# A change to a kernel

A Trainium2 kernel in Tile for eight cores. Each change is traced through the code before it is run; then its result is given, and at the end why.

## The inputs

From the reference program:

~~~python
kernel_name = 'mk_conv_seq_d2_conv_nchw128_4f1c5e'
~~~

The reference program's inputs, by name, type and shape, before any split over the cores:

~~~text
x: bfloat16 [4, 128, 64, 64]
L0_conv_norm_w: bfloat16 [128]
L0_conv_norm_b: bfloat16 [128]
L0_conv_qkv_w: bfloat16 [384, 128]
L0_conv_qkv_b: bfloat16 [384]
L0_conv_proj_w: bfloat16 [128, 128]
L0_conv_proj_b: bfloat16 [128]
L1_conv_w1: bfloat16 [128, 128, 3, 3]
L1_conv_g1: bfloat16 [128]
L1_conv_b1: bfloat16 [128]
L1_conv_w_off: bfloat16 [18, 128, 3, 3]
L1_conv_b_off: bfloat16 [18]
L1_conv_w2: bfloat16 [128, 128, 3, 3]
L1_conv_g2: bfloat16 [128]
L1_conv_b2: bfloat16 [128]
~~~

## The kernel

This version passes the check below.

~~~python
import numpy as np
import ml_dtypes
import concourse.bass as bass
import concourse.tile as tile
from concourse import mybir
from concourse.libnrt import get_dma_mask_from_physical
from concourse.replica_groups import CoreAddress, logical_to_physical_core_id
BF = mybir.dt.bfloat16
F32 = mybir.dt.float32
ACT = mybir.ActivationFunctionType
ALU = mybir.AluOpType
AX = mybir.AxisListType
ET = mybir.EngineType
GROUPS = [list(range(8))]
NARMS = 512
EARLY = 5
SCHEDULE = """
hx00 hy00 PT9:V PT3:V PT4:V hx01 hy01 hy11 hp00 PT12:V PT2:V hp01 G0e:SS PT11:V G0b:SVSS PT7:V PT5:S PT13:V
G0d:SVSS PT6:V PT0:V G0c:VSSS PT1:V PT14:V G0a:SSVV hx11 PT15:V PT10:V s3_2:S s7_2:S s1_1:V s0_1:S s3_0:V
s3_1:S s2_0:S s2_1:V s0_2:S s2_2:S s0_0:V s7_1:S s1_2:V s1_0:S s6_1:V s4_0:S hy10 hp11 hx10 c0_0 s5_0:V s5_2:S
s4_1:V s6_0:S s6_2:S c0_1 hp10 s4_2:S G1c:SVSV s7_0:S s5_1:S c0_2 G1b:SVSV G1e:SV PT8:V G1d:SVSS c1_0 G1a:SVVS
c1_1 c1_2 s10_1:S s13_2:V s14_2:S s8_0:V s11_2:S s9_1:S s8_1:V s9_2:S s10_2:S s11_1:V s9_0:S s15_1:V s10_0:S
s11_0:V s8_2:S s15_0:S s15_2:S s14_1:V s13_1:S s13_0:V s14_0:V fa s12_0:S s12_1:V c2_0 c2_1 s12_2:S c2_2 c3_4
c3_3
"""
def input_shard_spec():
    return {"x": (("core_a", "core_b"), None, None, None)}
def _consts():
    ident = np.eye(128, dtype=np.float32)
    E = np.zeros((128, 176), np.float32)
    E8 = np.zeros((128, 176), np.float32)
    sel = np.zeros((128, 4, 128), np.float32)
    for t in range(4):
        for m in range(32):
            if m < 25:
                E[32 * t + m, 60 + (m // 5) * 14 + m % 5] = 1.0
            k = 7 * t + m - 25
            if m >= 25 and k < 25:
                E8[32 * t + m, 60 + (k // 5) * 14 + k % 5] = 1.0
            for j in range(2):
                for ax in range(2):
                    if m < 25:
                        tap, shift = 4 * j + t, m
                    elif j == 0 and k < 25:
                        tap, shift = 8, k
                    else:
                        tap, shift = None, None
                    for ch in range(4):
                        if tap is None:
                            sel[32 * ch + 18, 2 * j + ax, 32 * t + m] = 5.0
                        else:
                            sel[32 * ch + 9 * ax + tap, 2 * j + ax, 32 * t + m] = 1.0
                            sel[32 * ch + 18, 2 * j + ax, 32 * t + m] = -((shift // 5 if ax == 0 else shift % 5) - 2)
    odd = (np.arange(128) // 32 % 2)[:, None, None]
    sel = np.concatenate([sel * (1 - odd), sel * odd], axis=1)
    cb = np.concatenate([ident, E, E8, sel.reshape(128, 1024)], axis=1).astype(ml_dtypes.bfloat16)
    grp = np.zeros((128, 128), np.float32)
    for g in range(32):
        grp[4 * g:4 * g + 4, 4 * g:4 * g + 4] = 0.25
    one18 = np.zeros((128, 2), np.float32)
    one18[18::32, 0] = 1.0
    pick = np.zeros((128, 3), np.float32)
    pick[0:16:2, 0] = -0.125
    pick[1:16:2, 1] = 0.125
    pick[0:16:2, 2] = 0.125
    cf = np.concatenate([grp * 0.75, one18, ident, pick], axis=1).astype(np.float32)
    pos = np.zeros((2, 32, 2048), np.float32)
    n = np.arange(2048)
    for hh in range(2):
        pos[hh, 18] = 1.0
        pos[hh, 19] = 32 * hh + n // 64
        pos[hh, 20] = n % 64
    seld = np.zeros((32, 18, 128), np.float32)
    p = np.arange(128)
    for t in range(9):
        for ax in range(2):
            seld[9 * ax + t, 2 * t + ax] = 1.0
            seld[19 + ax, 2 * t + ax] = 1.0
            seld[18, 2 * t + ax] = (t % 3 - 1 - p % 64) if ax else (t // 3 - 1 - p // 64)
    mask = np.zeros((2, 128, 2), np.float32)
    mask[1, :, 0] = 1.0
    mask[0, :, 1] = 1.0
    return cb, cf, mask, pos, seld
def kernel(tc, ins, outs):
    nc = tc.nc
    out = outs[0]
    x = ins["x"]
    V, S, T, G = nc.vector, nc.scalar, nc.tensor, nc.gpsimd
    cb_np, cf_np, mask_np, pos_np, seld_np = _consts()
    cb_d = nc.inline_tensor(cb_np, name="constb")
    cf_d = nc.inline_tensor(cf_np, name="constf")
    mk_d = nc.inline_tensor(mask_np, name="constm")
    pos_d = nc.inline_tensor(pos_np, name="constp")
    seld_d = nc.inline_tensor(seld_np, name="consts")
    from contextlib import ExitStack
    es = ExitStack()
    with es:
        P1 = es.enter_context(tc.sbuf_pool(name="persist", bufs=1))
        st_pool = es.enter_context(tc.sbuf_pool(name="small", bufs=1))
        ats = ExitStack()
        AT = ats.enter_context(tc.sbuf_pool(name="attn", bufs=1))
        x2 = x.rearrange("b c h w -> (b c) (h w)")
        mh = P1.tile([128, 1], F32, name="mh")
        V.memset(mh[:], -0.5)
        warm = P1.tile([128, 1], F32, name="warm")
        S.activation(warm[:], mh[:], ACT.Exp)
        xs = AT.tile([128, 4096], BF, name="xs")
        for i in range(4):
            nc.sync.dma_start(out=xs[:, i * 1024:(i + 1) * 1024], in_=x2[:, i * 1024:(i + 1) * 1024])
        cb = P1.tile([128, 1504], BF, name="cb")
        nc.scalar.dma_start(out=cb[:, 0:128], in_=cb_d[:, 0:128])
        wqkv = P1.tile([128, 3, 128], BF, name="wqkv")
        nc.scalar.dma_start(out=wqkv[:], in_=ins["L0_conv_qkv_w"].rearrange("(t d) c -> d t c", t=3))
        cf = P1.tile([128, 261], F32, name="cf")
        nc.scalar.dma_start(out=cf[:], in_=cf_d[:, :])
        wp = P1.tile([128, 128], BF, name="wp")
        nc.scalar.dma_start(out=wp[:], in_=ins["L0_conv_proj_w"][:, :])
        vec = P1.tile([128, 10], BF, name="vec")
        vnames = ["L0_conv_norm_w", "L0_conv_norm_b", None, None, None, "L0_conv_proj_b",
                  "L1_conv_g1", "L1_conv_b1", "L1_conv_g2", "L1_conv_b2"]
        nc.gpsimd.dma_start(out=vec[:, 0:1], in_=ins["L0_conv_norm_w"].rearrange("(c o) -> c o", o=1))
        nc.gpsimd.dma_start(out=vec[:, 1:2], in_=ins["L0_conv_norm_b"].rearrange("(c o) -> c o", o=1))
        nc.gpsimd.dma_start(out=vec[:, 2:5], in_=ins["L0_conv_qkv_b"].rearrange("(t d) -> d t", t=3))
        pid = nc.partition_id()
        h = pid % 2
        partner = nc.s_assert_within(pid + 1 - 2 * h, 0, 7)
        xq = AT.tile([128, 2048], BF, name="xq")
        nc.sync.dma_start(out=xq[:], in_=x2[:, bass.ds(h * 2048, 2048)])
        w1n = AT.tile([128, 128, 9], BF, name="w1n")
        nc.sync.dma_start(out=w1n[:], in_=ins["L1_conv_w1"].rearrange("o c a b -> o c (a b)"))
        w2n = AT.tile([128, 128, 9], BF, name="w2n")
        nc.sync.dma_start(out=w2n[:], in_=ins["L1_conv_w2"].rearrange("o c a b -> o c (a b)"))
        won = AT.tile([18, 128, 9], BF, name="won")
        nc.sync.dma_start(out=won[:], in_=ins["L1_conv_w_off"].rearrange("o c a b -> o c (a b)"))
        nc.sync.dma_start(out=cb[:, 128:1504], in_=cb_d[:, 128:1504])
        for i, n in enumerate(vnames):
            if n and i >= 5:
                nc.sync.dma_start(out=vec[:, i:i + 1], in_=ins[n].rearrange("(c o) -> c o", o=1))
        mk = P1.tile([128, 2], F32, name="mk")
        nc.sync.dma_start(out=mk[:], in_=mk_d[bass.ds(h, 1), :, :].rearrange("o p f -> (o p) f"))
        boff = P1.tile([128, 1], BF, name="boff")
        G.memset(boff[:], 0.0)
        for i in range(4):
            nc.sync.dma_start(out=boff[32 * i:32 * i + 18, :], in_=ins["L1_conv_b_off"].rearrange("(c o) -> c o", o=1))
        ident = cb[:, 0:128]
        Em = cb[:, 128:304]
        Em8 = cb[:, 304:480]
        sel = cb[:, 480:1504].rearrange("p (g j m) -> p g j m", g=2, j=4)
        grp = cf[:, 0:128]
        idf = cf[:, 130:258]
        pick = cf[0:16, 258:261]
        def smalls(n, f=1, dt=F32, p=128):
            return st_pool.tile([p, f], dt, name=n)
        xT = AT.tile([128, 32, 130], BF, name="xT")
        G.memset(xT[:, :, 128:130], 1.0)
        one = P1.tile([128, 1], F32, name="one")
        G.memset(one[:], 1.0)
        yp = P1.tile([128, 34, 66], BF, name="yp")
        G.memset(yp[:], 0.0)
        o1 = P1.tile([128, 38, 70], BF, name="o1")
        G.memset(o1[:], 0.0)
        w1T = P1.tile([128, 9, 128], BF, name="w1T")
        w2T = P1.tile([128, 9, 128], BF, name="w2T")
        woT = P1.tile([128, 9, 32], BF, name="woT")
        G.memset(woT[:], 0.0)
        qq = AT.tile([128, 2048], BF, name="qq")
        Wf = P1.tile([128, 128], BF, name="Wf")
        fb = P1.tile([128, 1], F32, name="fb")
        EPS = 1e-5
        ybnd = P1.tile([128, 2, 64], BF, name="ybnd")
        yrcv = P1.tile([128, 8, 2, 64], BF, name="yrcv")
        z1 = AT.tile([128, 32, 64], BF, name="z1")
        pay = AT.tile([128, 384], BF, name="pay")
        rcv = AT.tile([128, 8, 384], BF, name="rcv")
        hal = AT.tile([128, 2, 192], BF, name="hal")
        bn1 = smalls("bn1", 30)
        def dummies(n, pool, name):
            pd = pool.tile([128, 512], F32, name=name)
            for _ in range(n):
                T.matmul(pd[:], ident, xs[:, 0:512], start=True, stop=True)
        def bn_moments(tag, bns, st=None):
            mv = smalls(tag + "mv", 2)
            if st is None:
                st = smalls(tag + "st", 3)
            V.bn_aggr(mv[:], bns[:])
            V.tensor_scalar(mv[:, 1:2], mv[:, 1:2], EPS, None, ALU.add)
            V.tensor_copy(st[:, 0:1], mv[:, 0:1])
            V.tensor_scalar(st[:, 2:3], mv[:, 0:1], -0.125, None, ALU.mult)
            V.scalar_tensor_tensor(st[:, 1:2], mv[:, 0:1], mv[:, 0:1], mv[:, 1:2], ALU.mult, ALU.add)
            alls = st_pool.tile([128, 8, st.shape[1]], F32, name=tag + "all")
            return st, alls
        def bn_affine(tag, alls, gcol, bcol):
            sm = smalls(tag + "sm", alls.shape[2])
            V.tensor_reduce(sm[:], alls[:].rearrange("p r f -> p f r"), axis=AX.X, op=ALU.add)
            nm = sm[:, 2:3]
            nv = smalls(tag + "nv")
            V.scalar_tensor_tensor(nv[:], sm[:, 0:1], nm, sm[:, 1:2], ALU.mult, ALU.add)
            rr = smalls(tag + "rr")
            G.tensor_tensor(rr[:], nv[:], mh[:], ALU.pow)
            aa = smalls(tag + "aa")
            V.tensor_tensor(aa[:], rr[:], vecf[:, gcol:gcol + 1], ALU.mult)
            bb = smalls(tag + "bb")
            V.scalar_tensor_tensor(bb[:], nm, aa[:], vecf[:, bcol:bcol + 1], ALU.mult, ALU.add)
            return aa, bb, sm
        with tc.psum_pool(name="ps", bufs=4) as psS, tc.psum_pool(name="pacc", bufs=2) as psA, \
                tc.sbuf_pool(name="pT", bufs=4) as pTp, tc.sbuf_pool(name="ox", bufs=2) as oxp, \
                tc.manual_schedule(engines={ET.PE, ET.Activation, ET.DVE}):
            vecf = P1.tile([128, 10], F32, name="vecf")
            def tokens(g):
                pt = psS.tile([128, 8, 128], BF, name="ps")
                for i in range(8):
                    kt = g * 8 + i
                    T.transpose(pt[:, i, :], xs[:, kt * 128:(kt + 1) * 128], ident)
                return lambda eng: eng(xT[:, g * 8:(g + 1) * 8, 0:128], pt[:])
            def conv_weights(k):
                wn, wT, m = ((w1n, w1T, 128), (w2n, w2T, 128), (won, woT, 18))[k // 3]
                t0 = 3 * (k % 3)
                pt = psS.tile([128, 3, 128], BF, name="ps")
                for t in range(3):
                    T.transpose(pt[:, t, 0:m], wn[:, :, t0 + t], ident[0:m, 0:m])
                return lambda eng: eng(wT[:, t0:t0 + 3, 0:m], pt[:, :, 0:m])
            bn = smalls("bn", 36)
            sums = smalls("sums", 4)
            junk = AT.tile([128, 512], BF, name="junk")
            dv, av = 0, 0
            for i in range(8):
                sl = xs[:, i * 512:(i + 1) * 512]
                if i in (1, 3):
                    S.activation(junk[:], sl, ACT.Copy, accum_out=sums[:, av:av + 1])
                    S.activation(junk[:], sl, ACT.Square, accum_out=sums[:, 2 + av:3 + av])
                    av += 1
                else:
                    V.bn_stats(bn[:, dv * 6:(dv + 1) * 6], sl)
                    dv += 1
            ev = tokens(0)
            setup = psA.tile([128, 2, 512], F32, name="acc")
            pA = setup[:, 0, :].rearrange("p (a b) -> p a b", a=4)
            gp = setup[:, 1, :]
            T.matmul(pA[:, 0, :], wqkv[:, 0, :], wqkv[:, 1, :], start=True, stop=True)
            pw = psS.tile([128, 128], BF, name="ps")
            T.transpose(pw[:], wp[:], ident)
            ev1 = tokens(1)
            ev(S.copy)
            At = smalls("At", 128, BF)
            S.mul(At[:], pA[:, 0, :], -1.0)
            wpT = smalls("wpT", 128, BF)
            S.copy(wpT[:], pw[:])
            T.matmul(pA[:, 1, :], wqkv[:, 2, :], wpT[:], start=True, stop=True)
            Wpv = smalls("Wpv", 128, BF)
            S.mul(Wpv[:], pA[:, 1, :], -1.0)
            ev1(S.copy)
            ev2 = tokens(2)
            dummies(2, psS, "ps")
            mv = smalls("mv", 2)
            s3 = smalls("s3", 2)
            V.tensor_reduce(s3[:], sums[:].rearrange("p (a b) -> p a b", a=2), axis=AX.X, op=ALU.add)
            V.bn_aggr(mv[:], bn[:])
            ms = smalls("ms", 3)
            V.tensor_scalar(s3[:], s3[:], 1.0 / 3072.0, None, ALU.mult)
            V.tensor_scalar(s3[:, 1:2], s3[:, 1:2], EPS / 0.75, None, ALU.add)
            V.tensor_tensor(ms[:, 0:1], mv[:, 0:1], s3[:, 0:1], ALU.add)
            V.tensor_tensor(s3[:, 1:2], mv[:, 1:2], s3[:, 1:2], ALU.add)
            V.scalar_tensor_tensor(ms[:, 1:2], mv[:, 0:1], mv[:, 0:1], s3[:, 1:2], ALU.mult, ALU.add)
            V.tensor_scalar(ms[:, 2:3], ms[:, 0:1], -1.0, None, ALU.mult)
            T.matmul(gp[:, 0:3], grp, ms[:], start=True, stop=True)
            gs = smalls("gs", 3)
            V.tensor_copy(gs[:], gp[:, 0:3])
            nv = smalls("nv")
            V.scalar_tensor_tensor(nv[:], gs[:, 0:1], gs[:, 2:3], gs[:, 1:2], ALU.mult, ALU.add)
            rs = smalls("rs")
            G.tensor_tensor(rs[:], nv[:], mh[:], ALU.pow)
            V.tensor_copy(vecf[:, 0:5], vec[:, 0:5])
            a0 = smalls("a0")
            V.tensor_tensor(a0[:], rs[:], vecf[:, 0:1], ALU.mult)
            Ata = smalls("Ata", 128, BF)
            V.tensor_scalar(Ata[:], pA[:, 0, :], a0[:], None, ALU.mult)
            nb0 = smalls("nb0", 1, BF)
            V.scalar_tensor_tensor(nb0[:], gs[:, 0:1], a0[:], vecf[:, 1:2], ALU.mult, ALU.subtract)
            a0s = smalls("a0s")
            V.tensor_scalar(a0s[:], a0[:], 128.0 ** -0.5, None, ALU.mult)
            for k in range(5):
                conv_weights(k)(S.copy)
            def queries(i):
                pQ = psS.tile([128, 512], F32, name="ps")
                T.matmul(pQ[:], Ata[:], xq[:, i * 512:(i + 1) * 512], start=True, stop=True)
                return lambda: V.tensor_scalar(qq[:, i * 512:(i + 1) * 512], pQ[:], a0s[:], qb[:], ALU.mult, ALU.add)
            q0 = queries(0)
            T.matmul(gp[:, 3:4], At[:], nb0[:], start=True, stop=False)
            T.matmul(gp[:, 3:4], wqkv[:, 1, :], vec[:, 2:3], start=False, stop=True)
            dummies(5, psS, "ps")
            qb = smalls("qb")
            V.tensor_scalar(qb[:], gp[:, 3:4], a0s[:], None, ALU.mult)
            q0()
            ev2(V.tensor_copy)
            ORDER = (0, 3, 2, 1)
            pTs, accs, post = {}, {}, {}
            def s_step(i):
                kt, q0 = i % 32, ORDER[i // 32] * 512
                ps = psS.tile([128, 512], F32, name="ps")
                T.matmul(ps[:], xs[:, kt * 128:(kt + 1) * 128], qq[:, q0:q0 + 512], start=True, stop=True)
                pT = pTp.tile([128, 512], BF, name="pT")
                S.activation(pT[:], ps[:], ACT.Exp)
                pTs[i] = pT
            def av_step(i):
                kt, n = i % 32, i // 32
                if kt == 0:
                    accs[n] = psA.tile([128, 2, 512], F32, name="acc")
                for qt in range(4):
                    T.matmul(accs[n][:, qt // 2, (qt % 2) * 129:(qt % 2) * 129 + 129],
                             pTs[i][:, qt * 128:(qt + 1) * 128], xT[:, kt, 0:129],
                             start=(kt == 0 and qt % 2 == 0), stop=(kt == 31), skip_group_check=True)
            rcs = smalls("rcs", 16)
            def normalise(n):
                acc = accs[n]
                rc = rcs[:, 4 * n:4 * n + 4]
                ox = oxp.tile([128, 4, 128], BF, name="ox")
                for qt in range(4):
                    c0 = (qt % 2) * 129
                    V.reciprocal(rc[:, qt:qt + 1], acc[:, qt // 2, c0 + 128:c0 + 129])
                for qt in range(4):
                    c0 = (qt % 2) * 129
                    if n == 3 and qt % 2:
                        S.activation(ox[:, qt, :], acc[:, qt // 2, c0:c0 + 128], ACT.Copy, scale=rc[:, qt:qt + 1])
                    else:
                        V.tensor_scalar(ox[:, qt, :], acc[:, qt // 2, c0:c0 + 128], rc[:, qt:qt + 1], None, ALU.mult)
                post[n] = ox
            def untoken(n):
                po = psS.tile([128, 512], BF, name="ps")
                for qt in range(4):
                    T.transpose(po[:, qt * 128:(qt + 1) * 128], post[n][:, qt, :], ident)
                oxT = oxp.tile([128, 512], BF, name="oxT")
                V.tensor_copy(oxT[:], po[:])
                post[n] = oxT
            def project(n):
                qi = ORDER[n]
                pj = psS.tile([128, 512], F32, name="ps")
                T.matmul(pj[:], Wf[:], post[n][:], start=True, stop=True)
                yv = yp[:, 1 + 8 * qi:9 + 8 * qi, 1:65]
                V.scalar_tensor_tensor(yv, pj[:].rearrange("p (r c) -> p r c", c=64), fb[:],
                                       xq[:, qi * 512:(qi + 1) * 512].rearrange("p (r c) -> p r c", c=64), ALU.add, ALU.add)
            def weights_f():
                V.tensor_scalar(Wf[:], pA[:, 1, :], a0[:], None, ALU.mult)
                V.tensor_copy(vecf[:, 5:10], vec[:, 5:10])
                for g in (6, 8):
                    V.tensor_scalar(vecf[:, g:g + 1], vecf[:, g:g + 1], 8.0 ** 0.5, None, ALU.mult)
                T.matmul(gp[:, 4:5], Wpv[:], nb0[:], start=True, stop=False)
                T.matmul(gp[:, 4:5], wpT[:], vec[:, 4:5], start=False, stop=True)
                V.tensor_tensor(fb[:], gp[:, 4:5], vecf[:, 5:6], ALU.add)
            s_step(0)
            s_step(1)
            weights_f()
            for i in range(2, 130):
                if i < 128:
                    s_step(i)
                av_step(i - 2)
                if i == 8:
                    tokens(3)(V.tensor_copy)
                if i in (12, 15, 18):
                    queries({12: 3, 15: 2, 18: 1}[i])()
                if i in (45, 48, 51, 54):
                    conv_weights((i - 45) // 3 + 5)(V.tensor_copy)
                n = (i - 33) // 32
                if n >= 0 and n < 4:
                    k = (i - 33) % 32
                    if k == 0:
                        normalise(n)
                    if n < 3 and k == 5:
                        untoken(n)
                    if n < 3 and k == 8:
                        project(n)
                    if n == 1 and k == 9:
                        V.tensor_copy(ybnd[:, 0, :], yp[:, 1, 1:65])
                        V.tensor_copy(ybnd[:, 1, :], yp[:, 32, 1:65])
                        with tc.collective(replica_groups=GROUPS, shared_outs=[yrcv[:]], sems=1) as cc:
                            inc = cc.remote_dma_broadcast_einops(
                                yrcv[:].rearrange("p r a b -> p r (a b)"), ybnd[:].rearrange("p a b -> p (a b)"),
                                remote_sem=cc.sems[0], repeat="R p f -> S p R f")
                            cc.wait_inc(cc.sems[0], inc, acquire=[yrcv[:]])
                    if n == 2 and k == 20:
                        for (r, e, m) in ((0, 1, 0), (33, 0, 1)):
                            V.tensor_scalar(yp[:, r, 1:65], yrcv[:, bass.ds(partner, 1), e, :].rearrange("p o f -> p (o f)"),
                                            mk[:, m:m + 1], None, ALU.mult)
                        bofff = P1.tile([128, 1], F32, name="bofff")
                        V.tensor_tensor(bofff[:], boff[:], cf[:, 128:129], ALU.add)
            pzs = {(3, None): psA.tile([128, 2, 512], F32, name="acc")}
            def conv1_taps(ch, dxs, first, last, half=None):
                key = (ch, half)
                if first and ch != 3:
                    pzs[key] = psA.tile([128, 2, 512], F32, name="acc") if ch == 0 else psS.tile([128, 512], F32, name="ps")
                nr = 8 if half is None else 4
                row = 8 * ch + (4 if half else 0)
                pz = pzs[key][:, 0, :] if ch in (0, 3) else pzs[key][:, 0:64 * nr]
                for dx in dxs:
                    for dy in range(3):
                        T.matmul(pz, w1T[:, 3 * dx + dy, :], yp[:, row + dx:row + dx + nr, dy:dy + 64],
                                 start=(first and dx == dxs[0] and dy == 0), stop=(last and dx == dxs[-1] and dy == 2))
                if last:
                    n = {3: 0, 0: 1, 2: 2, 1: 3}[ch] + (1 if half else 0)
                    V.bn_stats(bn1[:, n * 6:(n + 1) * 6], pz)
                    S.copy(z1[:, row:row + nr, :], pz.rearrange("p (r c) -> p r c", c=64))
            conv1_taps(3, (0, 1, 2), True, True)
            untoken(3)
            conv1_taps(0, (0, 1), True, False)
            project(3)
            conv1_taps(2, (1, 2), True, False)
            conv1_taps(0, (2,), False, True)
            V.tensor_copy(pay[:, 0:192], z1[:, 0:3, :].rearrange("p a b -> p (a b)"))
            V.tensor_copy(pay[:, 192:384], z1[:, 29:32, :].rearrange("p a b -> p (a b)"))
            conv1_taps(2, (0,), False, True)
            conv1_taps(1, (0, 1, 2), True, True, 0)
            conv1_taps(1, (0, 1, 2), True, True, 1)
            row1, all1 = bn_moments("n1", bn1)
            with tc.collective(replica_groups=GROUPS, shared_outs=[rcv[:], all1[:]], sems=2) as cc:
                inc2 = cc.remote_dma_broadcast_einops(rcv[:], pay[:], remote_sem=cc.sems[1], repeat="R p f -> S p R f")
                inc = cc.remote_dma_broadcast_einops(all1[:], row1[:], remote_sem=cc.sems[0], repeat="R p f -> S p R f")
                cc.wait_inc(cc.sems[0], inc, acquire=[all1[:]])
                cc.wait_inc(cc.sems[1], inc2, acquire=[rcv[:]])
            dummies(6, psS, "ps")
            a1, b1, _ = bn_affine("n1", all1, 6, 7)
            dummies(10, psS, "ps")
            G.tensor_copy(hal[:, 0], rcv[:, bass.ds(partner, 1), 192:384].rearrange("p o f -> p (o f)"))
            G.tensor_copy(hal[:, 1], rcv[:, bass.ds(partner, 1), 0:192].rearrange("p o f -> p (o f)"))
            o1p = P1.tile([128, 8, 38, 14], BF, name="o1p")
            def panels(r0, r1):
                w = o1[:, r0:r1, 0:14]
                src = bass.AP(w.tensor, w.offset, [w.ap[0], [8, 8], [70, r1 - r0], [1, 14]])
                V.tensor_copy(o1p[:, :, r0:r1, :], src)
            NA = 12
            S.activation(o1[:, 3:3 + NA, 3:67], z1[:, 0:NA, :], ACT.Relu, bias=b1[:], scale=a1[:])
            ht = AT.tile([128, 2, 192], BF, name="ht")
            zt = AT.tile([128, 32 - NA, 64], BF, name="zt")
            V.tensor_scalar(zt[:], z1[:, NA:32, :], a1[:], b1[:], ALU.mult, ALU.add)
            V.tensor_scalar(o1[:, 3 + NA:35, 3:67], zt[:], 0.0, None, ALU.max)
            V.tensor_scalar(ht[:], hal[:], a1[:], b1[:], ALU.mult, ALU.add)
            for (r, e) in ((0, 0), (35, 1)):
                V.tensor_scalar(o1[:, r:r + 3, 3:67], ht[:, e, :].rearrange("p (a b) -> p a b", b=64),
                                0.0, mk[:, e:e + 1], ALU.max, ALU.mult)
            panels(0, 14)
            panels(14, 38)
        ats.close()
        AG = es.enter_context(tc.sbuf_pool(name="agp", bufs=1))
        ag = AG.tile([128, 8, 2, 1024], BF, name="ag")
        cvs = ExitStack()
        CV = cvs.enter_context(tc.sbuf_pool(name="cv", bufs=1))
        off = P1.tile([128, 512], BF, name="off")
        PT = CV.tile([112, 128, 128], BF, name="PT")
        wgt = CV.tile([128, 2, 2048], BF, name="wgt")
        Gs = CV.tile([112, 2, 9, 2, 8, 64], BF, name="Gs")
        smp = CV.tile([128, 16, 9, 2, 64], BF, name="smp")
        z2s = CV.tile([128, 2048], F32, name="z2s")
        bn2 = smalls("bn2", 30)
        fin = P1.tile([128, 2, 1024], BF, name="fin")
        engines = []
        def evac(dst, src):
            (V.tensor_copy if engines.pop(0) == "V" else S.copy)(dst, src)
        with tc.psum_pool(name="bk", bufs=7) as bk, tc.psum_pool(name="bk2", bufs=1) as bk2, tc.sbuf_pool(name="hat", bufs=2) as hp, \
                tc.manual_schedule(engines={ET.PE, ET.Activation, ET.DVE}):
            den = smalls("den", 32)
            G.tensor_scalar(den[:, 0:16], rcs[:], 1e25, None, ALU.is_le)
            G.tensor_scalar(den[:, 16:32], rcs[:], 1e-30, None, ALU.is_ge)
            okc = smalls("okc", 2)
            okf = smalls("okf", 1)
            def flags():
                V.tensor_reduce(okc[:, 0:1], lim[:, 0], axis=AX.X, op=ALU.min)
                V.tensor_reduce(okc[:, 1:2], den[:], axis=AX.X, op=ALU.min)
                V.tensor_tensor(okf[:], okc[:, 0:1], okc[:, 1:2], ALU.mult)
                V.tensor_scalar(row2[:, 3:4], okf[:], -1.0, 1.0, ALU.mult, ALU.add)
            row2 = smalls("row2", 4)
            def patches(R):
                pt = bk.tile([112, 8, 128], BF, name="bk")
                for i in range(8):
                    T.transpose(pt[:, i, :], o1p[:, i, 2 * R:2 * R + 8, :].rearrange("p r c -> p (r c)"), ident)
                evac(PT[:, 8 * R:8 * R + 8, :], pt[:])
            hb = {}
            def hat_abs(H, j, ax):
                hb[H, j, ax] = hp.tile([128, 1024], BF, name="hb%d" % ax)
                phs = []
                for _ in range(2):
                    phs.append(bk.tile([128, 512], F32, name="bk"))
                for c in (0, 2, 1, 3):
                    k = slice(64 * (c // 2), 64 * (c // 2) + 64)
                    T.matmul(phs[c // 2][:, (c % 2) * 256:(c % 2) * 256 + 256], sel[k, c % 2, 2 * j + ax, :],
                             off[k, 256 * H:256 * H + 256], start=True, stop=True)
                for i in range(2):
                    S.activation(hb[H, j, ax][:, i * 512:(i + 1) * 512], phs[i][:], ACT.Abs)
            def hat_prod(H, j):
                for ax in range(2):
                    V.tensor_scalar(hb[H, j, ax][:], hb[H, j, ax][:], 1.0, -1.0, ALU.min, ALU.add)
                V.tensor_tensor(wgt[:, j, 1024 * H:1024 * H + 1024], hb[H, j, 0][:], hb[H, j, 1][:], ALU.mult)
            def weights(H, taps, avals):
                pgs = {(t, a): bk.tile([112, 8, 64], F32, name="bk") for a in avals for t in taps}
                for b in range(8):
                    for (t, a), pg in pgs.items():
                        tl = t % 4
                        sh = (a + t // 3) * 14 + b + t % 3
                        rows = slice(0, 128) if t == 8 else slice(32 * tl, 32 * tl + 32)
                        em = Em8 if t == 8 else Em
                        wv = wgt[rows, 0 if t == 8 else t // 4, :].rearrange("p (R a C b) -> p a b R C", a=2, b=8, C=8)
                        T.matmul(pg[:, b, :], em[rows, 60 - sh:60 - sh + 112], wv[:, a, b, 8 * H:8 * H + 8],
                                 start=True, stop=True)
                for (t, a), pg in pgs.items():
                    evac(Gs[:, H, t, a], pg[:])
            def sample(R, c0, nb):
                H = R // 8
                pb = bk.tile([128, 512], F32, name="bk")
                for i in range(nb):
                    blk = R * 8 + c0 + i
                    T.matmul(pb[:, i * 144:(i + 1) * 144], PT[:, blk, :], Gs[:, H, :, :, :, blk - 64 * H],
                             start=True, stop=True)
                evac(smp[:, R, :, :, 8 * c0:8 * (c0 + nb)].rearrange("p t a (i b) -> p (t a) i b", b=8),
                     pb[:, 0:nb * 144].rearrange("p (i ta b) -> p ta i b", i=nb, b=8))
            pzs = {}
            def conv2(ch, t0, t1, half=None):
                key = (ch, half)
                if t0 == 0:
                    pzs[key] = bk.tile([128, 512], F32, name="bk") if ch == 3 else bk2.tile([128, 512], F32, name="bk2")
                nr = 4 if half is None else 2
                r0 = 4 * ch + (2 if half else 0)
                pz = pzs[key][:, 0:128 * nr]
                for t in range(t0, t1):
                    T.matmul(pz.rearrange("p (R f) -> p R f", R=nr), w2T[:, t, :],
                             smp[:, r0:r0 + nr, t].rearrange("p R a c -> p R (a c)"), start=(t == 0), stop=(t == 8))
                if t1 == 9:
                    n = ch + (1 if half else 0)
                    V.bn_stats(bn2[:, n * 6:(n + 1) * 6], pz)
                    S.copy(z2s[:, r0 * 128:(r0 + nr) * 128], pz)
            T4, T8 = (0, 1, 2, 3), (4, 5, 6, 7)
            def step(u):
                u, engs = (u + ":").split(":")[:2]
                engines.extend(engs)
                k, v = u[0], u[1:]
                if k == "P":
                    patches(int(v[1:]))
                elif k == "s":
                    R, c = v.split("_")
                    sample(int(R), 3 * int(c), (3, 3, 2)[int(c)])
                elif k == "h":
                    if v[0] == "p":
                        hat_prod(int(v[1]), int(v[2]))
                    else:
                        hat_abs(int(v[1]), int(v[2]), "xy".index(v[0]))
                elif k == "G":
                    taps, av = {"a": (T4, (0,)), "b": (T4, (1,)), "c": (T8, (0,)), "d": (T8, (1,)), "e": ((8,), (0, 1))}[v[1]]
                    weights(int(v[0]), taps, av)
                elif k == "c":
                    ch, p = int(v[0]), int(v[2])
                    if p < 3:
                        conv2(ch, 3 * p, 3 * p + 3)
                    else:
                        conv2(ch, 0, 9, p - 3)
                elif k == "w":
                    T.matmul(bk.tile([128, 512], F32, name="bk")[:], ident, cb[:, 128:640], start=True, stop=True)
                elif u == "fa":
                    flags()
                else:
                    raise ValueError(u)
                assert not engines
            units = SCHEDULE.split()
            for H in range(2):
                pz = bk.tile([128, 512], F32, name="bk")
                for i in range(9):
                    for c in range(4):
                        dx, dy = ((1, 2, 0) if (H, c) == (0, 0) else (1, 0, 2))[i // 3], i % 3
                        r0 = 2 + 16 * H + 4 * c + dx
                        T.matmul(pz[32 * c:32 * c + 32, 0:256], woT[:, 3 * dx + dy, :], o1[:, r0:r0 + 4, 2 + dy:66 + dy],
                                 start=(i == 0), stop=(i == 8))
                    if H and i == EARLY:
                        step(units.pop(0))
                        step(units.pop(0))
                if H:
                    V.tensor_scalar(off[:, 256:512], pz[:, 0:256], bofff[:], None, ALU.add)
                else:
                    S.activation(off[:, 0:256], pz[:, 0:256], ACT.Identity, bias=bofff[:])
            lim = CV.tile([128, 2, 512], BF, name="lim")
            G.tensor_scalar(lim[:, 0], off[:], 2.0, None, ALU.is_le)
            G.tensor_scalar(lim[:, 1], off[:], -2.0, None, ALU.is_ge)
            G.tensor_tensor(lim[:, 0], lim[:, 0], lim[:, 1], ALU.mult)
            for u in units:
                step(u)
        with tc.psum_pool(name="pst2", bufs=1) as pst, tc.manual_schedule(engines={ET.Activation, ET.DVE}):
            row2, all2 = bn_moments("n2", bn2, row2)
            with tc.collective(replica_groups=GROUPS, shared_outs=[all2[:]], sems=1) as cc:
                inc = cc.remote_dma_broadcast_einops(all2[:], row2[:], remote_sem=cc.sems[0], repeat="R p f -> S p R f")
                cc.wait_inc(cc.sems[0], inc, acquire=[all2[:]])
            a2, b2, sm2 = bn_affine("n2", all2, 8, 9)
            def yc(ch):
                return yp[:, 1 + 8 * ch:9 + 8 * ch, 1:65]
            def zc(ch):
                return z2s[:, ch * 512:(ch + 1) * 512]
            def fc(ch):
                return fin[:, ch // 2, (ch % 2) * 512:(ch % 2) * 512 + 512]
            def rows(ap):
                return ap.rearrange("p (r c) -> p r c", c=64)
            V.scalar_tensor_tensor(rows(zc(0)), rows(zc(0)), a2[:], yc(0), ALU.mult, ALU.add)
            V.tensor_scalar(fc(0), zc(0), b2[:], 0.0, ALU.add, ALU.max)
            for ch in (1, 2, 3):
                S.activation(fc(ch), zc(ch), ACT.Identity, bias=b2[:], scale=a2[:])
                V.tensor_tensor(rows(fc(ch)), rows(fc(ch)), yc(ch), ALU.add)
                V.tensor_scalar(fc(ch), fc(ch), 0.0, None, ALU.max)
            pfl = pst.tile([128, 512], F32, name="pst")
            T.matmul(pfl[0:1, 0:1], sm2[:, 3:4], one[:], start=True, stop=True)
            badi = smalls("badi", 1, mybir.dt.int32, 1)
            V.tensor_copy(badi[:], pfl[0:1, 0:1])
        cvs.close()
        ow = out.rearrange("b c (h r) w -> b h c (r w)", h=2)
        ov = out.rearrange("b c (h q r) w -> b h q c (r w)", h=2, q=2)
        o4 = out.rearrange("b c (h q r) w -> b h q c (r w)", h=2, q=4)
        with tc.collective(replica_groups=GROUPS, shared_outs=[ag[:]], sems=14) as cc:
            for arm in tc.SwitchCoreId([ET.Pool, ET.SP, ET.Activation], n=NARMS):
                r = arm.logical % 8
                first = arm.logical - r
                cores = {k: logical_to_physical_core_id(first + k, arm.pa.node_id) for k in range(8)}
                root = CoreAddress.from_physical(cores[0])
                masks = {k: get_dma_mask_from_physical(cores[k], cores[0]) for k in range(1, 8)}
                if r:
                    for q in range(2):
                        cc.remote_dma(ag[:, r, q], fin[:, q], remote_sem=cc.sems[2 * r - 2 + q], pid=root.pnc,
                                      routing_id=root.rid, dma_engine_mask=masks[r])
                else:
                    for p in range(4):
                        (nc.scalar if p in (0, 3) else nc.sync).dma_start(
                            out=o4[0, 0, p], in_=fin[:, p // 2, (p % 2) * 512:(p % 2) * 512 + 512])
                    cc.wait_entry_barrier(synchronizes=[])
                    for q in range(2):
                        for k in range(1, 8):
                            cc.wait_inc(cc.sems[2 * k - 2 + q], bin(masks[k]).count("1"), acquire=[ag[:, k, q]])
                    for q in range(2):
                        for k in range(1, 8):
                            (nc.sync if bin(masks[k]).count("1") == 16 else nc.scalar).dma_start(
                                out=ov[k // 2, k % 2, q], in_=ag[:, k, q])
        bad = nc.values_load(badi[0:1, 0:1], min_val=0, max_val=65535,
                             skip_runtime_bounds_check_because="a count of flagged rows, used only in a comparison")
        with tc.If(bad > 0, preferred_fallthrough_block=False):
            sl = ExitStack()
            SB = sl.enter_context(tc.sbuf_pool(name="slow", bufs=1))
            W2 = sl.enter_context(tc.sbuf_pool(name="slow2", bufs=2))
            PS = sl.enter_context(tc.psum_pool(name="slowps", bufs=2))
            PA = sl.enter_context(tc.psum_pool(name="slowacc", bufs=2))
            def gather(src):
                with tc.collective(replica_groups=GROUPS, stream="exact", shared_outs=[ag[:]], sems=1) as cc:
                    inc = cc.remote_dma_broadcast_einops(agf, src, remote_sem=cc.sems[0], repeat="R p f -> S p R f")
                    cc.wait_inc(cc.sems[0], inc, acquire=[ag[:]])
            agf = ag[:].rearrange("p r q f -> p r (q f)")
            img = SB.tile([128, 66, 66], BF, name="img")
            win = SB.tile([128, 34, 66], BF, name="win")
            V.memset(img[:], 0.0)
            even = nc.s_assert_within(pid - h, 0, 6)
            def image(half):
                return agf[:, bass.ds(even + half, 1), :].rearrange("p o (r c) -> p (o r) c", c=64)
            xf = SB.tile([128, 4096], BF, name="xf")
            nc.sync.dma_start(out=xf[:], in_=x2[:, :])
            xo = SB.tile([128, 2048], BF, name="xo")
            nc.sync.dma_start(out=xo[:], in_=x2[:, bass.ds(h * 2048, 2048)])
            xt = SB.tile([128, 32, 130], BF, name="xt")
            V.memset(xt[:, :, 128:130], 1.0)
            for kt in range(32):
                pt = PS.tile([128, 128], BF, name="s")
                T.transpose(pt[:], xf[:, kt * 128:(kt + 1) * 128], ident)
                V.tensor_copy(xt[:, kt, 0:128], pt[:])
            qs = SB.tile([128, 2048], BF, name="qs")
            for i in range(4):
                pQ = PS.tile([128, 512], F32, name="s")
                T.matmul(pQ[:], Ata[:], xo[:, i * 512:(i + 1) * 512], start=True, stop=True)
                V.tensor_scalar(qs[:, i * 512:(i + 1) * 512], pQ[:], a0s[:], qb[:], ALU.mult, ALU.add)
            yl = SB.tile([128, 2048], BF, name="yl")
            with tc.For_i(0, 2048, 128) as q0:
                qt = SB.tile([128, 128], BF, name="qt")
                V.tensor_copy(qt[:], qs[:, bass.ds(q0, 128)])
                mx = SB.tile([128, 8], F32, name="mx")
                for kc in range(8):
                    ps = PS.tile([128, 512], F32, name="s")
                    T.matmul(ps[:], qt[:], xf[:, kc * 512:(kc + 1) * 512], start=True, stop=True)
                    V.tensor_reduce(mx[:, kc:kc + 1], ps[:], axis=AX.X, op=ALU.max)
                nm = SB.tile([128, 1], F32, name="nm")
                V.tensor_reduce(nm[:], mx[:], axis=AX.X, op=ALU.max)
                V.tensor_scalar(nm[:], nm[:], -1.0, None, ALU.mult)
                acc = PA.tile([128, 512], F32, name="a")
                for kc in range(8):
                    ps = PS.tile([128, 512], F32, name="s")
                    T.matmul(ps[:], qt[:], xf[:, kc * 512:(kc + 1) * 512], start=True, stop=True)
                    pe = W2.tile([128, 512], BF, name="pe")
                    S.activation(pe[:], ps[:], ACT.Exp, bias=nm[:])
                    for i in range(4):
                        pt = PS.tile([128, 128], BF, name="s")
                        T.transpose(pt[:], pe[:, i * 128:(i + 1) * 128], ident)
                        pT = W2.tile([128, 128], BF, name="pTs")
                        V.tensor_copy(pT[:], pt[:])
                        kt = 4 * kc + i
                        T.matmul(acc[:, 0:129], pT[:], xt[:, kt, 0:129], start=(kt == 0), stop=(kt == 31))
                rc = SB.tile([128, 1], F32, name="rcs")
                V.reciprocal(rc[:], acc[:, 128:129])
                ox = SB.tile([128, 128], BF, name="oxs")
                V.tensor_scalar(ox[:], acc[:, 0:128], rc[:], None, ALU.mult)
                pt = PS.tile([128, 128], BF, name="s")
                T.transpose(pt[:], ox[:], ident)
                oxT = SB.tile([128, 128], BF, name="oxTs")
                V.tensor_copy(oxT[:], pt[:])
                pj = PS.tile([128, 128], F32, name="s")
                T.matmul(pj[:], Wf[:], oxT[:], start=True, stop=True)
                V.scalar_tensor_tensor(yl[:, bass.ds(q0, 128)], pj[:], fb[:], xo[:, bass.ds(q0, 128)], ALU.add, ALU.add)
            def window():
                V.tensor_copy(win[:], img[:, bass.ds(h * 32, 34), :])
            gather(yl[:])
            for half in range(2):
                V.tensor_copy(img[:, 1 + 32 * half:33 + 32 * half, 1:65], image(half))
            window()
            def stats(tag, zs, gcol, bcol):
                bns = SB.tile([128, 24], F32, name=tag + "bns")
                for ch in range(4):
                    V.bn_stats(bns[:, ch * 6:(ch + 1) * 6], zs[:, ch * 512:(ch + 1) * 512])
                row, allr = bn_moments(tag, bns)
                with tc.collective(replica_groups=GROUPS, stream="exact", shared_outs=[allr[:]], sems=1) as cc:
                    inc = cc.remote_dma_broadcast_einops(allr[:], row[:], remote_sem=cc.sems[0], repeat="R p f -> S p R f")
                    cc.wait_inc(cc.sems[0], inc, acquire=[allr[:]])
                return bn_affine(tag, allr, gcol, bcol)[:2]
            zs = SB.tile([128, 2048], F32, name="zs")
            zb = SB.tile([128, 2048], BF, name="zb")
            for ch in range(4):
                pz = PS.tile([128, 512], F32, name="s")
                for t in range(9):
                    T.matmul(pz[:], w1T[:, t, :], win[:, 8 * ch + t // 3:8 * ch + t // 3 + 8, t % 3:t % 3 + 64],
                             start=(t == 0), stop=(t == 8))
                V.tensor_copy(zs[:, ch * 512:(ch + 1) * 512], pz[:])
            a1s, b1s = stats("s1", zs, 6, 7)
            V.tensor_copy(zb[:], zs[:])
            gather(zb[:])
            for half in range(2):
                S.activation(img[:, 1 + 32 * half:33 + 32 * half, 1:65], image(half), ACT.Relu, bias=b1s[:], scale=a1s[:])
            window()
            oT = SB.tile([128, 32, 128], BF, name="oT")
            flat = xf
            V.tensor_copy(flat[:].rearrange("p (r c) -> p r c", c=64), img[:, 1:65, 1:65])
            for kt in range(32):
                pt = PS.tile([128, 128], BF, name="s")
                T.transpose(pt[:], flat[:, kt * 128:(kt + 1) * 128], ident)
                V.tensor_copy(oT[:, kt, :], pt[:])
            rhs = SB.tile([32, 2048], F32, name="rhs")
            nc.sync.dma_start(out=rhs[:], in_=pos_d[bass.ds(h, 1), :, :].rearrange("o p f -> (o p) f"))
            for ch in range(4):
                pz = PS.tile([128, 512], F32, name="s")
                for t in range(9):
                    T.matmul(pz[0:32, :], woT[:, t, :], win[:, 8 * ch + t // 3:8 * ch + t // 3 + 8, t % 3:t % 3 + 64],
                             start=(t == 0), stop=(t == 8))
                V.tensor_scalar(rhs[0:18, ch * 512:(ch + 1) * 512], pz[0:18, :], bofff[0:18, :], None, ALU.add)
            sd = SB.tile([32, 18, 128], F32, name="sd")
            nc.sync.dma_start(out=sd[:], in_=seld_d[:, :, :])
            sm = SB.tile([128, 9 * 2048], BF, name="sm")
            with tc.For_i(0, 9, 1) as t:
                sx = SB.tile([32, 2, 128], F32, name="sx")
                V.tensor_copy(sx[:], sd[:, bass.ds(2 * t, 2), :])
                for ch in range(4):
                    cs = slice(ch * 512, (ch + 1) * 512)
                    pu = PS.tile([128, 512], F32, name="s")
                    T.matmul(pu[:], sx[:, 0, :], rhs[:, cs], start=True, stop=True)
                    ux = SB.tile([128, 512], F32, name="ux")
                    V.tensor_copy(ux[:], pu[:])
                    pu = PS.tile([128, 512], F32, name="s")
                    T.matmul(pu[:], sx[:, 1, :], rhs[:, cs], start=True, stop=True)
                    hy = SB.tile([128, 512], F32, name="hy")
                    S.activation(hy[:], pu[:], ACT.Abs)
                    V.tensor_scalar(hy[:], hy[:], 1.0, -1.0, ALU.min, ALU.add)
                    acc = PA.tile([128, 512], F32, name="a")
                    for kt in range(32):
                        hx = W2.tile([128, 512], F32, name="hx")
                        V.tensor_scalar(hx[:], ux[:], -2.0 * kt, None, ALU.add)
                        S.activation(hx[:], hx[:], ACT.Abs)
                        V.tensor_scalar(hx[:], hx[:], 1.0, -1.0, ALU.min, ALU.add)
                        wt = W2.tile([128, 512], BF, name="wt")
                        V.tensor_tensor(wt[:], hx[:], hy[:], ALU.mult)
                        T.matmul(acc[:], oT[:, kt, :], wt[:], start=(kt == 0), stop=(kt == 31))
                    V.tensor_copy(sm[:, bass.ds(t * 2048 + ch * 512, 512)], acc[:])
            for ch in range(4):
                pz = PS.tile([128, 512], F32, name="s")
                for t in range(9):
                    T.matmul(pz[:], w2T[:, t, :], sm[:, t * 2048 + ch * 512:t * 2048 + ch * 512 + 512],
                             start=(t == 0), stop=(t == 8))
                V.tensor_copy(zs[:, ch * 512:(ch + 1) * 512], pz[:])
            a2s, b2s = stats("s2", zs, 8, 9)
            V.scalar_tensor_tensor(zs[:], zs[:], a2s[:], yl[:], ALU.mult, ALU.add)
            S.activation(zb[:], zs[:], ACT.Relu, bias=b2s[:])
            gather(zb[:])
            for r in range(8):
                nc.sync.dma_start(out=ow[r // 2, r % 2], in_=agf[:, r, :])
            sl.close()
~~~

## The check

Each version is built for the chip and then run in the instruction-level simulator with its race detector on. The run must end, and the outputs must be finite and agree with the reference within bounds. A version can fail by a data race, a semaphore race, a deadlock, NaN or inf, wrong values, a read of memory that it has not written, or a refusal by the build. The simulator fills memory that was never written with NaN and refuses most reads of bytes that still belong to an earlier tile. Tile gives a tile its slot at its first write; tiles of one tag take their slots in the order in which the code first writes them, while other ready work may be reordered; a deadlock over slots is found when the kernel is built. The race detector takes semaphore waits and drains, with what follows from them, as order. Queue order serves between TensorE's matmuls and transposes, except in the row-tile case below; on another engine it does not order a compute instruction's write after an earlier compute instruction's read, whatever the distance. It also counts as data races, when nothing orders them, two engines on one PSUM bank and 32-partition quadrant, reads included; two matmuls from different row tiles of one tiling mode into one bank and quadrant; and two Pool instructions in which different Q7 cores both read or both write the same 16 partitions, the cores being counted from each operand's start partition. A wait on an engine's compute instruction covers its earlier compute instructions. Most reads of SBUF or PSUM bytes last written under another tensor's name are refused, padding included.

## Change 1, to the kernel above

~~~diff
--- before.py
+++ after.py
@@ -15,13 +15,13 @@
 NARMS = 512
 EARLY = 5
 SCHEDULE = """
-hx00 hy00 PT9:V PT3:V PT4:V hx01 hy01 hy11 hp00 PT12:V PT2:V hp01 G0e:SS PT11:V G0b:SVSS PT7:V PT5:S PT13:V
-G0d:SVSS PT6:V PT0:V G0c:VSSS PT1:V PT14:V G0a:SSVV hx11 PT15:V PT10:V s3_2:S s7_2:S s1_1:V s0_1:S s3_0:V
-s3_1:S s2_0:S s2_1:V s0_2:S s2_2:S s0_0:V s7_1:S s1_2:V s1_0:S s6_1:V s4_0:S hy10 hp11 hx10 c0_0 s5_0:V s5_2:S
-s4_1:V s6_0:S s6_2:S c0_1 hp10 s4_2:S G1c:SVSV s7_0:S s5_1:S c0_2 G1b:SVSV G1e:SV PT8:V G1d:SVSS c1_0 G1a:SVVS
-c1_1 c1_2 s10_1:S s13_2:V s14_2:S s8_0:V s11_2:S s9_1:S s8_1:V s9_2:S s10_2:S s11_1:V s9_0:S s15_1:V s10_0:S
-s11_0:V s8_2:S s15_0:S s15_2:S s14_1:V s13_1:S s13_0:V s14_0:V fa s12_0:S s12_1:V c2_0 c2_1 s12_2:S c2_2 c3_4
-c3_3
+hx00 hy00 PT1:V hy01 hy10 hp00 PT9:V PT10:V PT0:V hx01 hx11 PT5:V PT3:V hp01 hy11 G0e:SS G0a:VSVS PT4:V PT13:S
+PT8:V G0d:SVSS PT2:V PT6:V G0c:SVSS PT7:V PT15:V G0b:VSSV hx10 PT12:V PT14:V s0_0:S s0_2:V s3_0:S s3_1:S
+s1_0:V s3_2:S s4_2:S s1_2:V s4_0:V s0_1:S s1_1:S s2_0:V s7_2:S s7_1:V s2_1:S s2_2:S s6_1:S s5_1:S hp11 s6_0:S
+s4_1:V s5_2:S PT11:V s7_0:S s5_0:S hp10 c0_0 G1d:SVSS c0_1 G1c:SVSS c0_2 s6_2:V G1e:SV G1b:SVSV c1_0 G1a:SVSV
+c1_1 c1_2 s15_2:S s13_1:V s13_2:S s11_1:S s8_1:V s14_1:S s9_1:V s12_0:S s9_2:V s10_2:S s11_2:V s10_0:S s15_1:V
+s10_1:S s14_2:V s11_0:S s15_0:S s14_0:V s9_0:S s8_0:S s12_1:S s12_2:S s13_0:V s8_2:V c3_4 c2_0 c2_1 c2_2 c3_3
+fa
 """
 def input_shard_spec():
     return {"x": (("core_a", "core_b"), None, None, None)}
@@ -420,11 +420,11 @@
             dummies(10, psS, "ps")
             G.tensor_copy(hal[:, 0], rcv[:, bass.ds(partner, 1), 192:384].rearrange("p o f -> p (o f)"))
             G.tensor_copy(hal[:, 1], rcv[:, bass.ds(partner, 1), 0:192].rearrange("p o f -> p (o f)"))
-            o1p = P1.tile([128, 8, 38, 14], BF, name="o1p")
-            def panels(r0, r1):
-                w = o1[:, r0:r1, 0:14]
-                src = bass.AP(w.tensor, w.offset, [w.ap[0], [8, 8], [70, r1 - r0], [1, 14]])
-                V.tensor_copy(o1p[:, :, r0:r1, :], src)
+            o1p = P1.tile([128, 2, 8, 22, 14], BF, name="o1p")
+            def panels(H):
+                w = o1[:, 16 * H:16 * H + 22, 0:14]
+                src = bass.AP(w.tensor, w.offset, [w.ap[0], [8, 8], [70, 22], [1, 14]])
+                V.tensor_copy(o1p[:, H], src)
             NA = 12
             S.activation(o1[:, 3:3 + NA, 3:67], z1[:, 0:NA, :], ACT.Relu, bias=b1[:], scale=a1[:])
             ht = AT.tile([128, 2, 192], BF, name="ht")
@@ -435,14 +435,16 @@
             for (r, e) in ((0, 0), (35, 1)):
                 V.tensor_scalar(o1[:, r:r + 3, 3:67], ht[:, e, :].rearrange("p (a b) -> p a b", b=64),
                                 0.0, mk[:, e:e + 1], ALU.max, ALU.mult)
-            panels(0, 14)
-            panels(14, 38)
+            panels(0)
+            panels(1)
         ats.close()
         AG = es.enter_context(tc.sbuf_pool(name="agp", bufs=1))
         ag = AG.tile([128, 8, 2, 1024], BF, name="ag")
         cvs = ExitStack()
         CV = cvs.enter_context(tc.sbuf_pool(name="cv", bufs=1))
         off = P1.tile([128, 512], BF, name="off")
+        oT = ag[:].rearrange("p r q f -> p (r q f)")[:, 0:5632].rearrange("p (h t c) -> p h t c", h=2, c=128)
+        oD = tc.dram_tile([2, 2464, 128], BF, name="oD")
         PT = CV.tile([112, 128, 128], BF, name="PT")
         wgt = CV.tile([128, 2, 2048], BF, name="wgt")
         Gs = CV.tile([112, 2, 9, 2, 8, 64], BF, name="Gs")
@@ -466,11 +468,18 @@
                 V.tensor_tensor(okf[:], okc[:, 0:1], okc[:, 1:2], ALU.mult)
                 V.tensor_scalar(row2[:, 3:4], okf[:], -1.0, 1.0, ALU.mult, ALU.add)
             row2 = smalls("row2", 4)
-            def patches(R):
-                pt = bk.tile([112, 8, 128], BF, name="bk")
-                for i in range(8):
-                    T.transpose(pt[:, i, :], o1p[:, i, 2 * R:2 * R + 8, :].rearrange("p r c -> p (r c)"), ident)
-                evac(PT[:, 8 * R:8 * R + 8, :], pt[:])
+            def positions(H, t0, t1, eng):
+                pt = bk.tile([128, 8, 128], BF, name="bk")
+                f = o1p[:, H].rearrange("p a b c -> p (a b c)")
+                for t in range(t0, t1):
+                    T.transpose(pt[0:112, t - t0, :], f[:, 112 * t:112 * t + 112], ident)
+                eng(oT[0:112, H, t0:t1, :], pt[0:112, 0:t1 - t0, :])
+            def patches(H):
+                nc.sync.dma_start(out=oD[H].rearrange("(t p) c -> p t c", p=112), in_=oT[0:112, H])
+                for r in range(8):
+                    src = oD[H, 28 * r:28 * r + 112, :]
+                    ap = bass.AP(src.tensor, src.offset, [[128, 112], [22 * 14 * 128, 8], [1, 128]])
+                    nc.sync.dma_start(out=PT[:, 64 * H + 8 * r:64 * H + 8 * r + 8, :], in_=ap)
             hb = {}
             def hat_abs(H, j, ax):
                 hb[H, j, ax] = hp.tile([128, 1024], BF, name="hb%d" % ax)
@@ -530,7 +539,7 @@
                 engines.extend(engs)
                 k, v = u[0], u[1:]
                 if k == "P":
-                    patches(int(v[1:]))
+                    engines.clear()
                 elif k == "s":
                     R, c = v.split("_")
                     sample(int(R), 3 * int(c), (3, 3, 2)[int(c)])
@@ -569,6 +578,10 @@
                         step(units.pop(0))
                 if H:
                     V.tensor_scalar(off[:, 256:512], pz[:, 0:256], bofff[:], None, ALU.add)
+                    for k in range(2):
+                        for t in (0, 8, 16):
+                            positions(k, t, min(t + 8, 22), V.tensor_copy)
+                        patches(k)
                 else:
                     S.activation(off[:, 0:256], pz[:, 0:256], ACT.Identity, bias=bofff[:])
             lim = CV.tile([128, 2, 512], BF, name="lim")
~~~

### Trace

1. The diff, in order.
   - `SCHEDULE`: units are reordered, and `fa` moves to the end.
   - `o1p`: [128,8,38,14] becomes [128,2,8,22,14], and `panels` now takes H.
   - New `oT`: a view of the first 5632 elements of `ag`. New DRAM tile `oD` [2,2464,128].
   - `patches`: eight PE transposes per R are replaced by `positions` (PE into tag `bk`, DVE copy into `oT`) plus DMAs `oT`→`oD`→`PT`.
   - `P` units: they now only do `engines.clear()`.
   - Offset loop, H=1: six `positions` calls and two `patches` calls follow the write of `off[:, 256:512]`.

2. Schedule: do engine letters and tile counts match? `G0e:SS` covers two tiles (tap 8, two avals). `G0a:VSVS`, `G0d:SVSS`, `G0c:SVSS`, `G0b:VSSV` and the G1 units carry four each, and `G1e:SV` two. Each sample carries one letter. `P` letters are cleared before `assert not engines`, so the assert holds.

3. Schedule: is every producer earlier than its reader?
   - All G0 units precede `s0_0`, the first sample. `hp00` precedes `G0e` and `G0a`, and `hp01` precedes `G0d`. `hp11` and `hp10` precede `G1d`.
   - R 0–3: each with parts 0, 1, 2 before `c0_0`. R 4–7: the last is `s6_2`, before `c1_0`.
   - `G1a` precedes `s15_2`. R 8–11 are complete before `c2_0`, R 14–15 before `c3_4`, and R 12–13 before `c3_3`.
   - `fa` reads `lim`, assigned before the loop over `units`, and writes `row2[:, 3:4]` before `bn_moments("n2", bn2, row2)` and the broadcast.

   Nothing is consumed ahead of its producer.

4. Can `hat` slots deadlock (two per tag)? Tag hb0 order: hx00, hx01, hx11, hx10. Tag hb1: hy00, hy01, hy10, hy11. `hy10` is third on hb1 and stands before `hp00`, so its ACT write waits for `hp00` to release hy00. `hp00` runs on DVE and needs only hx00 and hy00, both written earlier on ACT. DVE ahead of it has the `off` add and six position copies, fed by PE transposes issued before hy01. No edge returns to ACT's hy10. hx11 takes hx00's slot, after `hp00` in the text. hy11 and hx10 follow `hp01`, which frees the remaining pair. No cycle.

5. Can `bk` slots (seven) deadlock? First writes run: pz H0 (1), pz H1 (2), hx00 (3, 4), hy00 (5, 6), positions 1 (7). Positions 2 needs pz H0, released by ACT's Identity, which stands ahead of the hat work. Positions 3 needs pz H1, released by DVE's `off` add, ahead of the copies. Positions 4 to 6 can take hx00 and hy00 slots, released by ACT Abs before hy01 and hy10. `bk2` serves c0, c1, c2 one after another, and c3 uses `bk`. No cycle here either.

6. `panels(H)`: H=0 copies rows 0–21 and H=1 rows 16–37, the end of o1's 38. Column reach is 7·8+14=70, exactly o1's width. The output `o1p[:, H]` is [128,8,22,14], matching the source dims [8,8],[70,22],[1,14]. The rows come from ACT and DVE writes that the tracker sees under `o1`, which its memset also covers.

7. `positions`: per H there are 8·22·14=2464 positions = 22·112. Calls cover t 0–7, 8–15, 16–21. The last transposes columns 2352..2463. `pt` [128,8,128] bf16 is 2048 bytes, one bank. Each transpose writes 112 partitions and 128 columns at unit step; the Trainium skill's PSUM page says such even, 4-byte-aligned pairs land at their own addresses. The copy reads only `pt[0:112, 0:t1-t0]`, all written. PE write and DVE read of one bank are joined by the tile dependency.

8. `oT`: 2·22·128=5632 elements of `ag`'s 16384, so it fits. Only partitions 0–111 are written, and the DMA reads only `oT[0:112, H]`. Reader and writer share the tensor name. The slow path's `oT = SB.tile(...)` rebinds the name only after both helpers have run.

9. `oD` round trip. Store: partition p, block t goes to row 112t+p, with all 2464 rows of each half written. Load: for r=0, i=0, rows 0..111. For r=3, i=4: 84+1232=1316..1427. For r=7, i=7: 196+2156=2352..2463, the last row. Position within a panel is row·14+col, so 28r selects local rows 2r..2r+7. The old code took rows 2R with R=8H+r, equal to 16H+2r. Destination 64H+8r+i equals `sample`'s `blk = R * 8 + c0 + i`. Values agree.

10. Is the load ordered after the store? The skill's DMA page says two DMAs on one queue are not ordered and only the completion semaphore serves. `oD` is a Tile DRAM tile and the hand-built AP keeps `src.tensor`, as the `o1` AP does, so the dependency hook sees the read after the write and emits that wait. The builder's treatment of `tc.dram_tile` is not printed.

11. Can another core's write into the root's `ag` race the root's use of `oT`? `ag[:, 1]` and `ag[:, 2]` overlap `oT` bytes. The chain is: DVE copy, store DMA, completion wait, load DMA into `PT`, `sample` on PE, evacuation, `conv2`, `bn_stats`, `row2`, broadcast. The sender's `cc.wait_inc` on `all2` precedes `a2`, `fin` and its `remote_dma`. Both halves feed this chain, so every `oT` access is ordered first. The bytes' earlier use as AT tiles is separated by the pool release.

12. Space in the sampling phase, tiles rounded to 32 bytes: persist about 37984 with `o1p` at 9856, small about 3392, `ag` 32768, CV 32768+8192+36864+36864+8192+2048=124928, hat 8192. The sum is 207264 against about 208 KiB. It fits by about 5,500 bytes.

13. DMA shape: 112 partitions divide by 16. One load has 896 runs of 256 bytes, far below the descriptor limit. SBUF destination partitions come from dim 0. Both sides are bf16, so no cast on SP.

14. Weighing. The riskiest new access is the reuse of `ag` beneath remote writes. It closes through the `all2` wait: `inc = cc.remote_dma_broadcast_einops(all2[:], row2[:]` cannot leave before PT was loaded and used. The DRAM round trip rests on Tile's tracking. Indices, slots and space all close, so the forecast is a pass.

Verdict before the run: it passes the check (chance of passing: 82 in 100).

### Result

The version passed the check.

## Why change 1 passed

A near version read memory that it had not written, or went out of bounds:

~~~text
concourse.bass_interp.WorkerFailure: Worker process crashed during simulation: 1 (exit code 1), 2 (exit code 1), 3 (exit code 1), 4 (exit code 1), 5 (exit code 1), 6 (exit code 1), 7 (exit code 1), 8 (exit code 1)
Worker 1 raised RuntimeError: Attempt to read data for psum tensor bk_1769 (id: 177) accessed memory that's potentially conflicting with
- bk_1719 (line 490, id: 171)
(The other workers' errors are in this exception's `raised`, and on stderr.)
~~~

From that version to this one:

~~~diff
--- before.py
+++ after.py
@@ -444,6 +444,6 @@
         CV = cvs.enter_context(tc.sbuf_pool(name="cv", bufs=1))
         off = P1.tile([128, 512], BF, name="off")
-        oT = ag[:].rearrange("p r q f -> p (r q f)")[:, 0:5120].rearrange("p (h t c) -> p h t c", h=2, c=128)
-        oD = tc.dram_tile([2, 2560, 128], BF, name="oD")
+        oT = ag[:].rearrange("p r q f -> p (r q f)")[:, 0:5632].rearrange("p (h t c) -> p h t c", h=2, c=128)
+        oD = tc.dram_tile([2, 2464, 128], BF, name="oD")
         PT = CV.tile([112, 128, 128], BF, name="PT")
         wgt = CV.tile([128, 2, 2048], BF, name="wgt")
@@ -473,10 +473,8 @@
                 f = o1p[:, H].rearrange("p a b c -> p (a b c)")
                 for t in range(t0, t1):
-                    n = min(128, 2464 - 128 * t)
-                    T.transpose(pt[0:n, t - t0, :], f[:, 128 * t:128 * t + n], ident)
-                n = 32 if t1 == 20 else 128
-                eng(oT[:, H, t0:t1, :], pt[:, 0:t1 - t0, :])
+                    T.transpose(pt[0:112, t - t0, :], f[:, 112 * t:112 * t + 112], ident)
+                eng(oT[0:112, H, t0:t1, :], pt[0:112, 0:t1 - t0, :])
             def patches(H):
-                nc.sync.dma_start(out=oD[H].rearrange("(t p) c -> p t c", p=128), in_=oT[:, H])
+                nc.sync.dma_start(out=oD[H].rearrange("(t p) c -> p t c", p=112), in_=oT[0:112, H])
                 for r in range(8):
                     src = oD[H, 28 * r:28 * r + 112, :]
@@ -583,5 +581,5 @@
                     for k in range(2):
                         for t in (0, 8, 16):
-                            positions(k, t, min(t + 8, 20), V.tensor_copy)
+                            positions(k, t, min(t + 8, 22), V.tensor_copy)
                         patches(k)
                 else:
~~~

The place where it could most easily have broken is the last partial block of a transposed half. Each half of `o1p` has 8·22·14 = 2464 positions.

The near version cut them into 128s. That makes 20 blocks, 19 full and the last holding 2464 − 2432 = 32. Its third call (t 16 to 19) wrote only `pt[0:32, 3, :]` of its last block, yet copied `pt[:, 0:t1 - t0, :]` over all 128 partitions. `n = 32 if t1 == 20 else 128` was computed and never used. Partitions 32 to 127 of that block still belonged to an earlier `bk` tile. The message says the read of `bk_1769` met bytes of `bk_1719`; `bk_1769` is a third-call tile, since only those copies read more of a `bk` tile than had been written, and line 490, given for `bk_1719`, is the `phs.append(bk.tile(` of `hat_abs`. The rule, from the check, is that most reads of bytes still belonging to an earlier tile are refused.

This version uses 22·112 = 2464. Every transpose fills `pt[0:112, t - t0, :]`, and the copy reads exactly `pt[0:112, 0:t1 - t0, :]`. `oT[0:112, H]` and `oD` with 2464 rows follow the same cut.

The other exposed place, `oT` lying in `ag`, holds because a peer's `fin` depends on `all2`. The root's `row2` in `all2` comes only after its samples have read `PT`, filled through `oT` and `oD`.

The trace in hindsight. The forecast was right. Step 7 decided it: 22·112 = 2464, the last columns are 2352 to 2463, and the copied region equals the written one. Step 5's claim that positions 3 needs the slot of pz H1 is in doubt: DVE runs the third call of H=0 first, and in the near version the refused bytes were those of a `hat_abs` tile (line 490), not of pz H1. The absence of a cycle does not turn on it. The counts in steps 9, 12 and 13 recompute: 1316 to 1427, 207264 bytes with about 5,500 left, and 896 runs. Step 10 rested on the unprinted treatment of `tc.dram_tile`. The pass settles, for the simulator, that its write and reads are ordered, and likewise that the `hat` and `bk` slots of steps 4 and 5 build without a deadlock. A chip run is not run.

To carry over. When a transposed buffer is cut into blocks evacuated together, divide the length by the block size and compare the last block's written partitions with those the shared copy reads.
